# A change to a kernel

A Trainium2 kernel in Tile for eight cores. Each change is traced through the code before it is run; then its result is given, and at the end why.

## The inputs

From the reference program:

~~~python
kernel_name = 'mk_adaln_d1_jaxref_r2_c5599c'
~~~

The reference program's inputs, by name, type and shape, before any split over the cores:

~~~text
L0_attn_u: bfloat16 [4, 2048, 512]
L0_attn_W_omega: bfloat16 [64, 512]
L0_attn_b_omega: bfloat16 [64]
L0_attn_W_zeta: bfloat16 [64, 512]
L0_attn_b_zeta: bfloat16 [64]
L0_attn_W_B: bfloat16 [128, 512]
L0_attn_b_B: bfloat16 [128]
L0_attn_C: bfloat16 [512, 128]
L0_attn_D_mat: bfloat16 [512, 512]
L0_ffn_W_r: bfloat16 [512, 512]
L0_ffn_W_k: bfloat16 [512, 512]
L0_ffn_W_v: bfloat16 [512, 512]
L0_ffn_mu_r: bfloat16 [512]
L0_ffn_mu_k: bfloat16 [512]
L0_c: bfloat16 [4, 512]
L0_wmod: bfloat16 [512, 3072]
~~~

## The kernel

This version passes the check below.

~~~python
import contextlib
import numpy as np
import concourse.bass as bass
import concourse.tile as tile
from concourse import mybir
from concourse.libnrt import PhysicalAddress
from concourse.replica_groups import logical_to_physical_core_id
from concourse.kernels.custom_comms.operand import get_peer_info
BF = mybir.dt.bfloat16
F32 = mybir.dt.float32
AF = mybir.ActivationFunctionType
ALU = mybir.AluOpType
ET = mybir.EngineType
POS = [0, 4, 2, 6, 1, 5, 3, 7]
INV = [POS.index(j) for j in range(8)]
GROUP = [list(range(8))]
def input_shard_spec():
    return {
        "L0_c": (("core_a", "core_b"), None),
        "L0_attn_u": (("core_a", "core_b"), "hbm", None),
    }
def physical(arm, rank):
    base = arm.logical - arm.logical % 8
    return PhysicalAddress.from_phys(logical_to_physical_core_id(base + rank, arm.node_id_4), node_id=arm.node_id_4)
def bc(ap, axis, n):
    sh = list(ap.shape)
    sh.insert(axis, n)
    return ap.unsqueeze(axis).to_broadcast(sh)
def kernel(tc, ins, outs):
    nc = tc.nc
    V, A, G, T_ = nc.vector, nc.scalar, nc.gpsimd, nc.tensor
    out = outs[0][:].rearrange("b t d -> (b t) d")
    usl = ins["L0_attn_u"][:].rearrange("b t d -> (b t) d").rearrange("(p j) d -> p j d", j=8)
    tab = np.zeros((8, 128, 8), np.float32)
    for r in range(1, 8, 2):
        tab[r, :, r - 1] = 1.0
    ident_d = nc.inline_tensor(np.eye(128, dtype=np.float32), name="ident_tab")
    tab_d = nc.inline_tensor(tab.reshape(8 * 128, 8), name="rank_tab")
    es = contextlib.ExitStack()
    P = es.enter_context(tc.tile_pool(name="sb", bufs=1))
    W = es.enter_context(tc.tile_pool(name="work", bufs=3))
    PS = es.enter_context(tc.tile_pool(name="ps", bufs=1, space=bass.MemoryType.PSUM))
    recvb = P.tile([128, 7, 8, 512], BF, name="recvb")
    flat = recvb[:].rearrange("p r j d -> p (r j d)")
    wmod = flat[:, 0:12288].rearrange("p (k n) -> p k n", k=4)
    dnat = flat[:, 12288:14336].rearrange("p (k n) -> p k n", k=4)
    wnat = {nm: flat[:, 14336 + 2048 * i : 16384 + 2048 * i].rearrange("p (k n) -> p k n", k=4) for i, nm in enumerate(("W_r", "W_k", "W_v"))}
    cnat = flat[:, 20480:20992].rearrange("p (k c m) -> p k c m", k=4, c=2)
    wp = flat[:, 20992:21504]
    wb = flat[:, 21504:22016]
    cdup = flat[:, 22016:23040].rearrange("p (k c a m) -> p k c a m", k=4, c=2, a=2)
    x = P.tile([128, 8, 512], BF, name="x")
    identf = P.tile([128, 128], F32, name="identf")
    c4 = P.tile([4, 128], BF, name="c4")
    brow = P.tile([4, 64], BF, name="brow")
    mrow = P.tile([8, 128], BF, name="mrow")
    rtab = P.tile([128, 8], F32, name="rtab")
    wm = ins["L0_wmod"][:, :].rearrange("(k p) n -> p k n", p=128)
    def nat(nm):
        return ins[nm][:, :].rearrange("(k p) e -> p k e", p=128)
    epst = P.tile([128, 1], F32, name="epst")
    dum = P.tile([128, 4], F32, name="dum")
    G.memset(epst[:], 1e-5)
    nc.sync.dma_start(out=x[:, 0::4, :], in_=usl[:, 0::4, :])
    A.dma_start(out=c4[:], in_=ins["L0_c"][:, :].rearrange("a (k p) -> (a k) p", p=128))
    A.dma_start(out=x[:, 2::4, :], in_=usl[:, 2::4, :])
    A.activation(dum[:, 0:1], epst[:], AF.Sigmoid)
    nc.sync.dma_start(out=identf[:], in_=ident_d[:, :])
    nc.sync.dma_start(out=x[:, 1::4, :], in_=usl[:, 1::4, :])
    nc.sync.dma_start(out=x[:, 3::4, :], in_=usl[:, 3::4, :])
    for k in range(0, 4, 2):
        nc.sync.dma_start(out=wmod[:, k : k + 2, 0:1024], in_=wm[:, k : k + 2, 0:1024])
    nc.sync.dma_start(out=wp[0:64, :], in_=ins["L0_attn_W_omega"][:, :])
    nc.sync.dma_start(out=wp[64:128, :], in_=ins["L0_attn_W_zeta"][:, :])
    nc.sync.dma_start(out=wb[:], in_=ins["L0_attn_W_B"][:, :])
    nc.sync.dma_start(out=wmod[:, :, 1024:1536], in_=wm[:, :, 1024:1536])
    nc.sync.dma_start(out=dnat[:], in_=nat("L0_attn_D_mat"))
    nc.sync.dma_start(out=cnat[:], in_=ins["L0_attn_C"][:, :].rearrange("(k p) (c m) -> p k c m", p=128, c=2))
    nc.sync.dma_start(out=mrow[0:4, :], in_=ins["L0_ffn_mu_r"][:].rearrange("(k p) -> k p", p=128))
    nc.sync.dma_start(out=mrow[4:8, :], in_=ins["L0_ffn_mu_k"][:].rearrange("(k p) -> k p", p=128))
    nc.sync.dma_start(out=wnat["W_k"][:], in_=nat("L0_ffn_W_k"))
    nc.sync.dma_start(out=wnat["W_r"][:], in_=nat("L0_ffn_W_r"))
    nc.sync.dma_start(out=wmod[:, :, 1536:3072], in_=wm[:, :, 1536:3072])
    nc.sync.dma_start(out=wnat["W_v"][:], in_=nat("L0_ffn_W_v"))
    nc.sync.dma_start(out=rtab[:], in_=tab_d[bass.ds(nc.sync.partition_id() * 128, 128), :])
    man = es.enter_context(contextlib.ExitStack())
    man.enter_context(tc.manual_schedule())
    sg = P.tile([4, 128], F32, name="sg")
    sc = P.tile([4, 128], BF, name="sc")
    ka = P.tile([128, 3, 2, 64], BF, name="ka")
    kb = P.tile([128, 3, 2, 64], BF, name="kb")
    shl = P.tile([64, 192], F32, name="shl")
    TT_ = P.tile([128, 3, 2, 2, 65], BF, name="TT")
    mhalf = P.tile([128, 2], F32, name="mhalf")
    ident = P.tile([128, 128], BF, name="ident")
    A.activation(sg[:], c4[:], AF.Sigmoid)
    A.activation(dum[:, 3:4], epst[:], AF.Abs_reciprocal_sqrt)
    A.dma_start(out=brow[0:1, :], in_=ins["L0_attn_b_omega"][:].unsqueeze(0))
    A.dma_start(out=brow[1:2, :], in_=ins["L0_attn_b_zeta"][:].unsqueeze(0))
    A.dma_start(out=brow[2:4, :], in_=ins["L0_attn_b_B"][:].rearrange("(a m) -> a m", a=2))
    G.memset(mhalf[:], -0.5)
    G.memset(shl[:], 0.0)
    G.tensor_mul(sc[:], sg[:], c4[:])
    G.tensor_copy(ident[:], identf[:])
    G.tensor_copy(shl[:, 64:128], identf[0:64, 0:64])
    for t in (ka, kb):
        G.memset(t[:, :, :, 0:32], 0.0)
        G.memset(t[:, 0, 0, 0:32], 1.0)
        G.memset(t[:, 1, 1, 0:32], 1.0)
    G.memset(TT_[:, :, :, 1, 64:65], 0.0)
    def rstd(dst, var):
        G.tensor_scalar(dst, var, 1e-5, None, ALU.add)
        G.tensor_tensor(dst, dst, mhalf[:, 0 : dst.shape[1]], ALU.pow)
    xn = P.tile([128, 8, 512], BF, name="xn", tag="xn")
    mv1 = P.tile([128, 8, 2], F32, name="mv1")
    rs1 = P.tile([128, 8], F32, name="rs1")
    nm1 = P.tile([128, 8], F32, name="nm1")
    scT = P.tile([128, 4], BF, name="scT")
    modc = P.tile([128, 6, 4], F32, name="modc")
    cols = P.tile([128, 12], F32, name="cols")
    wpT = P.tile([128, 2, 4, 128], BF, name="wpT")
    hT = P.tile([128, 4, 8, 128], BF, name="hT")
    def stats(q):
        for j in (q, q + 4):
            st = W.tile([128, 6], F32, name="st")
            V.bn_stats(st[:], x[:, j, :])
            V.bn_aggr(mv1[:, j, :], st[:])
        A.activation(rs1[:, q::4], mv1[:, q::4, 1], AF.Abs_reciprocal_sqrt, bias=epst[:])
    def normalise(q, engines):
        V.scalar_tensor_tensor(nm1[:, q::4], mv1[:, q::4, 0], -1.0, rs1[:, q::4], ALU.mult, ALU.mult)
        for j, eng in zip((q, q + 4), engines):
            if eng is A:
                A.activation(xn[:, j, :], x[:, j, :], AF.Identity, bias=nm1[:, j : j + 1], scale=rs1[:, j : j + 1])
            else:
                V.tensor_scalar(xn[:, j, :], x[:, j, :], rs1[:, j : j + 1], nm1[:, j : j + 1], ALU.mult, ALU.add)
    def mod_mm(vs):
        pm = PS.tile([128, 24], F32, name="pm", tag="small", bufs=1)
        for v in vs:
            for b in range(4):
                for k in range(4):
                    T_.matmul(pm[:, v * 4 + b : v * 4 + b + 1], wmod[:, k, v * 512 + b * 128 : v * 512 + (b + 1) * 128], scT[:, k : k + 1], start=(k == 0), stop=(k == 3))
        lo, hi = vs[0], vs[-1] + 1
        return modc[:, lo:hi, :], pm[:, lo * 4 : hi * 4].rearrange("p (a b) -> p a b", b=4)
    def gate(v):
        t = W.tile([128, 4], F32, name="gt")
        m = W.tile([128, 4], F32, name="gm_")
        G.tensor_scalar(t[:], modc[:, v, :], 0.0, 2.0, ALU.is_ge, ALU.mult)
        G.tensor_scalar(t[:], t[:], -1.0, None, ALU.add)
        G.tensor_mul(m[:], modc[:, v, :], t[:])
        G.tensor_scalar(m[:], m[:], 0.25, None, ALU.max)
        G.tensor_mul(modc[:, v, :], m[:], t[:])
    def transposes(src, tag="pt", bufs=3):
        pt = PS.tile([128, 128 * len(src)], BF, name="pt", tag=tag, bufs=bufs)
        for i, s_ in enumerate(src):
            T_.transpose(pt[:, i * 128 : (i + 1) * 128], s_, ident[:])
        return pt
    def x_transposes(g):
        return [transposes([xn[:, POS[g * 4 + i], k * 128 : (k + 1) * 128] for k in (kk, kk + 1) for i in range(4)]) for kk in (0, 2)]
    def evacuate(g, pts):
        for k in range(4):
            dst = hT[:, k, g * 4 : g * 4 + 4, :]
            src = pts[k // 2][:, (k % 2) * 512 : (k % 2) * 512 + 512].rearrange("p (j t) -> p j t", j=4)
            if k % 2 == 0:
                A.activation(dst, src, AF.Identity, bias=modc[:, 0, k : k + 1], scale=modc[:, 1, k : k + 1])
            else:
                V.tensor_scalar(dst, src, modc[:, 1, k : k + 1], modc[:, 0, k : k + 1], ALU.mult, ALU.add)
    pj = {}
    def project(g):
        for nm, i, lo in (("om", 0, 0), ("fz", 1, 0), ("fy", 1, 64), ("ze", 0, 64)):
            if g == 0:
                pj[nm] = PS.tile([128, 512], F32, name="p_" + nm, tag="mm", bufs=4)
            for k in range(4):
                for h in range(2):
                    T_.matmul(pj[nm][h * 64 : h * 64 + 64, g * 256 : g * 256 + 256], wpT[:, i, k, lo : lo + 64], hT[:, k, g * 4 : g * 4 + 4, h * 64 : h * 64 + 64], start=(k == 0), stop=(k == 3), skip_group_check=True)
    def keep_warm(n, rhs):
        pw = PS.tile([128, 512], F32, name="pw", tag="mm", bufs=4)
        for _ in range(n):
            T_.matmul(pw[:], ident[:], rhs, start=True, stop=True)
    stats(0)
    ptc = PS.tile([128, 4], BF, name="ptc", tag="small", bufs=1)
    T_.transpose(ptc[:], sc[:], ident[0:4, 0:4])
    keep_warm(11, x[:, 0, :])
    stats(2)
    V.tensor_copy(scT[:], ptc[:])
    normalise(0, (A, A))
    stats(1)
    normalise(2, (A, A))
    stats(3)
    normalise(1, (V, A))
    dst, src = mod_mm([0, 1])
    V.tensor_copy(dst, src)
    V.tensor_scalar(modc[:, 1, :], modc[:, 1, :], 1.0, None, ALU.add)
    normalise(3, (V, V))
    pts0 = x_transposes(0)
    ptw = transposes([w_[:, k * 128 : (k + 1) * 128] for w_ in (wp, wb) for k in range(4)])
    keep_warm(5, x[:, 0, :])
    V.tensor_copy(wpT[:], ptw[:].rearrange("p (a k d) -> p a k d", a=2, k=4))
    evacuate(0, pts0)
    pb = PS.tile([128, 12], BF, name="pb", tag="small", bufs=1)
    T_.transpose(pb[0:64, 0:4], brow[:], ident[0:4, 0:4])
    T_.transpose(pb[64:128, 0:4], brow[:], ident[0:4, 0:4])
    V.tensor_copy(cols[:, 0:4], pb[:, 0:4])
    V.tensor_scalar(cols[:, 1:2], cols[:, 1:2], -1.0, None, ALU.mult)
    V.tensor_scalar(cols[:, 3:4], cols[:, 3:4], 100.0, None, ALU.mult)
    pts1 = x_transposes(1)
    evacuate(1, pts1)
    A.activation(dum[:, 2:3], epst[:], AF.Softplus)
    project(0)
    project(1)
    dst, src = mod_mm([2])
    d = P.tile([128, 512], F32, name="d")
    om = P.tile([128, 512], F32, name="om")
    omc = P.tile([128, 512], F32, name="omc")
    g = P.tile([128, 512], F32, name="g")
    s = P.tile([128, 512], F32, name="s")
    gb = P.tile([128, 512], BF, name="gb")
    gm = P.tile([128, 512], BF, name="gm")
    a = P.tile([128, 512], BF, name="a")
    F = P.tile([128, 2, 512], BF, name="F")
    X1 = P.tile([128, 3, 2, 256], BF, name="X1")
    pr = P.tile([128, 256], BF, name="pr")
    ta = P.tile([128, 256], BF, name="ta")
    tb = P.tile([128, 2, 256], BF, name="tb")
    tg = P.tile([128, 256], BF, name="tg")
    e, l = slice(0, 256), slice(256, 512)
    for q in (e, l):
        A.activation(om[:, q], pj["om"][:, q], AF.Softplus, bias=cols[:, 0:1])
    A.copy(dst, src)
    A.activation(dum[:, 1:2], om[:, 511:512], AF.Abs_reciprocal_sqrt)
    gate(2)
    V.tensor_scalar(F[:, 0, :], pj["fz"][:], cols[:, 2:3], None, ALU.add)
    V.tensor_scalar(F[:, 1, :], pj["fy"][:], 100.0, cols[:, 3:4], ALU.mult, ALU.add)
    V.tensor_add(tb[:, 1, :], F[:, 0, e], F[:, 1, e])
    for q in (e, l):
        V.tensor_scalar(omc[:, q], om[:, q], 1e-4, 100.0, ALU.max, ALU.min)
        V.scalar_tensor_tensor(g[:, q], omc[:, q], 1e-4, omc[:, q], ALU.mult, ALU.mult)
        A.activation(s[:, q], g[:, q], AF.Abs_reciprocal_sqrt, bias=1.0)
        G.tensor_copy(gb[:, q], g[:, q])
    for q in (e, l):
        A.activation(s[:, q], s[:, q], AF.Square)
        G.tensor_scalar(gm[:, q], g[:, q], -1.0, 1.0, ALU.mult, ALU.add)
    for q in (e, l):
        A.activation(d[:, q], pj["ze"][:, q], AF.Sigmoid, bias=cols[:, 1:2], scale=-1.0)
    A.activation(dum[:, 1:2], d[:, 511:512], AF.Abs_reciprocal_sqrt)
    V.tensor_mul(ta[:], gb[:, l], F[:, 1, e])
    V.tensor_sub(tb[:, 0, :], F[:, 0, e], ta[:])
    V.scalar_tensor_tensor(tg[:], gb[:, e], -1.0, gb[:, l], ALU.mult, ALU.subtract)
    for q in (e, l):
        V.tensor_mul(a[:, q], d[:, q], s[:, q])
    DT = P.tile([128, 4, 512], BF, name="DT")
    CT = P.tile([128, 2, 512], BF, name="CT")
    WT = {}
    def weight(dst, src, scale=False):
        for kk in (0, 2):
            pt = transposes([src[:, b, k * 128 : (k + 1) * 128] for k in (kk, kk + 1) for b in range(4)])
            A.copy(dst[:, kk : kk + 2, :], pt[:].rearrange("p (k n) -> p k n", k=2))
    for nm in ("W_k", "W_r", "W_v"):
        WT[nm] = P.tile([128, 4, 512], BF, name="T" + nm)
    G.tensor_mul(dnat[:], dnat[:], bc(modc[:, 2, :], 2, 512))
    for dup in range(2):
        G.tensor_mul(cdup[:, :, :, dup, :].rearrange("p k c m -> p k c m"), cnat[:], bc(bc(modc[:, 2, :], 2, 2), 3, 64))
    weight(WT["W_k"], wnat["W_k"])
    weight(WT["W_r"], wnat["W_r"])
    weight(DT, dnat)
    pt = transposes([cdup[:, b, cpt].rearrange("p a m -> p (a m)") for cpt in range(2) for b in range(4)])
    A.copy(CT[:, 0, :], pt[:, 0:512])
    A.mul(CT[:, 1, :], pt[:, 512:1024], 0.01)
    x1 = P.tile([128, 8, 512], BF, name="x1")
    n2 = P.tile([128, 8, 512], BF, name="n2", tag="xn")
    h2 = P.tile([128, 4, 9, 128], BF, name="h2")
    yps = {}
    def attn_pre(j, tag="mm", bufs=4):
        ps = yps[j] = PS.tile([128, 512], F32, name="y", tag=tag, bufs=bufs)
        for k in range(4):
            T_.matmul(ps[:], hT[:, k, INV[j], :], DT[:, k, :], start=(k == 0), stop=False, skip_group_check=True)
        T_.matmul(ps[:], ident[:], x[:, j, :], start=False, stop=False, skip_group_check=True)
    dst, src = mod_mm([3, 4, 5])
    A.copy(dst, src)
    G.tensor_scalar(modc[:, 4, :], modc[:, 4, :], 1.0, None, ALU.add)
    gate(5)
    pb2 = PS.tile([128, 8], BF, name="pb2", tag="small", bufs=1)
    T_.transpose(pb2[:], mrow[:], ident[0:8, 0:8])
    A.copy(cols[:, 4:12], pb2[:])
    G.tensor_mul(wnat["W_v"][:], wnat["W_v"][:], bc(modc[:, 5, :], 2, 512))
    for j in (3, 4):
        attn_pre(j)
    def combine(dst, x1, x2, n):
        pd = P.tile([128, 2, 3, 2, n], BF, name="pd", tag="pd")
        for k in range(2):
            V.tensor_mul(pd[:, k], bc(x2[:, k], 1, 3), bc(x1[:, :, k], 2, 2))
        V.tensor_add(pd[:, 0, 2], pd[:, 0, 2], x2[:, 2])
        V.tensor_add(dst, pd[:, 0], pd[:, 1])
    V.tensor_mul(pr[:], a[:, e], a[:, l])
    V.tensor_scalar(X1[:, 0, 1, :], pr[:], 2.0, None, ALU.mult)
    V.tensor_mul(tb[:], tb[:], bc(a[:, l], 1, 2))
    V.tensor_add(X1[:, 2], tb[:], F[:, :, l])
    V.tensor_mul(X1[:, 0, 0, :], pr[:], gm[:, l])
    V.tensor_mul(X1[:, 1, 1, :], pr[:], gm[:, e])
    V.tensor_mul(X1[:, 1, 0, :], tg[:], pr[:])
    X2 = P.tile([128, 3, 2, 128], BF, name="X2")
    X3 = P.tile([128, 3, 2, 64], BF, name="X3")
    combine(X2[:], X1[:, :, :, 0:128], X1[:, :, :, 128:256], 128)
    combine(X3[:], X2[:, :, :, 0:64], X2[:, :, :, 64:128], 64)
    combine(ka[:, :, :, 32:64], X3[:, :, :, 0:64:2], X3[:, :, :, 1:64:2], 32)
    fin, nxt = ka, kb
    for sh in (1, 2, 4, 8, 16):
        combine(nxt[:, :, :, 32:64], fin[:, :, :, 32 - sh : 64 - sh], fin[:, :, :, 32:64], 32)
        fin, nxt = nxt, fin
    topf = P.tile([128, 6], F32, name="topf")
    V.tensor_copy(topf[:], fin[:, :, :, 63].rearrange("p c r -> p (c r)"))
    ph = PS.tile([64, 6], F32, name="ph", tag="small", bufs=1)
    T_.matmul(ph[:], identf[:, 64:128], topf[:], start=True, stop=True)
    weight(WT["W_v"], wnat["W_v"])
    for j in (5, 7):
        attn_pre(j)
    hi = P.tile([64, 6], F32, name="hi")
    V.tensor_copy(hi[:], ph[:])
    def affine(dst, m, st_, nm):
        t1 = P.tile([64, 2], F32, name="af" + nm)
        V.scalar_tensor_tensor(t1[:], m[:, 0:2], st_[:, 0:1], m[:, 4:6], ALU.mult, ALU.add)
        V.scalar_tensor_tensor(dst, m[:, 2:4], st_[:, 1:2], t1[:], ALU.mult, ALU.add)
    lo_ = topf[0:64, :]
    tot = P.tile([64, 2], F32, name="tot")
    affine(tot[:], hi[:], lo_[:, 4:6], "t")
    every = P.tile([64, 8, 2], F32, name="every")
    with tc.collective(replica_groups=GROUP, shared_outs=[every[:]], sems=1) as cc:
        (recv,) = cc.sems
        inc = cc.remote_dma_broadcast_einops(every[:], tot[:], remote_sem=recv, repeat="R p f -> S p R f")
        V.tensor_copy(TT_[:, :, :, 0, 0:65:2], fin[:, :, :, 31:64])
        combine(TT_[:, :, :, 0, 1:64:2], fin[:, :, :, 31:63], X3[:, :, :, 0:64:2], 32)
        combine(TT_[:, :, :, 1, 0:64], TT_[:, :, :, 0, 0:64], X2[:, :, :, 0:64], 64)
        cc.wait_inc(recv, inc, acquire=[every[:]])
    cin = P.tile([64, 2], F32, name="cin")
    ev = P.tile([64, 2, 8], F32, name="ev")
    V.tensor_mul(ev[:], every[:].rearrange("p r f -> p f r"), bc(rtab[0:64, :], 1, 2))
    V.tensor_reduce(cin[:], ev[:], axis=mybir.AxisListType.X, op=ALU.add)
    ini1 = P.tile([64, 2], F32, name="ini1")
    affine(ini1[:], lo_, cin[:], "i")
    pini = PS.tile([128, 2], F32, name="pini", tag="small", bufs=1)
    T_.matmul(pini[:], shl[:, 64:192], cin[:], start=True, stop=False)
    T_.matmul(pini[:], shl[:, 0:128], ini1[:], start=False, stop=True)
    ini = P.tile([128, 2], F32, name="ini")
    V.tensor_copy(ini[:], pini[:])
    S = P.tile([128, 2, 8, 64], BF, name="S")
    X7 = P.tile([128, 2, 64], BF, name="X7")
    t2 = P.tile([128, 2, 2, 64], F32, name="t2")
    t3 = P.tile([128, 2, 64], F32, name="t3")
    gsl = lambda t, lo_c, n: t[:, :, lo_c : lo_c + n, :].rearrange("p r a c -> p r (a c)")
    def leaf(p0):
        c0 = slice(p0 * 64, p0 * 64 + 128)
        sp = gsl(S, p0, 2)
        tl = W.tile([128, 128], BF, name="tl", bufs=2)
        ul = W.tile([128, 2, 128], BF, name="ul", bufs=2)
        V.tensor_mul(tl[:], gb[:, c0], sp[:, 1])
        V.tensor_add(ul[:, 1, :], sp[:, 0], sp[:, 1])
        V.tensor_sub(ul[:, 0, :], sp[:, 0], tl[:])
        V.tensor_mul(ul[:], ul[:], bc(a[:, c0], 1, 2))
        V.tensor_add(gsl(S, p0 + 4, 2), ul[:], F[:, :, c0])
    def attn_state(j):
        if j not in yps:
            attn_pre(j)
        ps = yps[j]
        for cpt in range(2):
            for h in range(2):
                sl = slice(h * 64, h * 64 + 64)
                lh = X7[sl, cpt, :] if j == 7 else S[sl, cpt, INV[j + 1], :]
                T_.matmul(ps[sl, :], lh, CT[sl, cpt, :], start=False, stop=(cpt == 1), skip_group_check=True)
    def x1_out(j):
        A.copy(x1[:, j, :], yps[j][:])
    mv2 = P.tile([128, 8, 2], F32, name="mv2")
    rs2 = P.tile([128, 8], F32, name="rs2")
    def ln2_stats(j, on_pool=False):
        st = W.tile([128, 6], F32, name="st2")
        V.bn_stats(st[:], x1[:, j, :])
        V.bn_aggr(mv2[:, j, :], st[:])
        if on_pool:
            rstd(rs2[:, j : j + 1], mv2[:, j, 1:2])
        else:
            A.activation(rs2[:, j : j + 1], mv2[:, j, 1:2], AF.Abs_reciprocal_sqrt, bias=epst[:])
    def ln2(j):
        V.tensor_scalar(n2[:, j, :], x1[:, j, :], mv2[:, j, 0:1], rs2[:, j : j + 1], ALU.subtract, ALU.mult)
    def h2_transposes(js):
        return [transposes([n2[:, j, k * 128 : (k + 1) * 128] for k in (kk, kk + 1) for j in js]) for kk in (0, 2)]
    def h2_evacuate(js, pts, vector=()):
        n = len(js)
        for k in range(4):
            dst = h2[:, k, js[0] + 1 : js[0] + 1 + n, :]
            src = pts[k // 2][:, (k % 2) * n * 128 : (k % 2 + 1) * n * 128].rearrange("p (j t) -> p j t", j=n)
            if k not in vector:
                A.activation(dst, src, AF.Identity, bias=modc[:, 3, k : k + 1], scale=modc[:, 4, k : k + 1])
            else:
                V.tensor_scalar(dst, src, modc[:, 4, k : k + 1], modc[:, 3, k : k + 1], ALU.mult, ALU.add)
    xm = {}
    def views(j0):
        return [h2[:, :, b : b + 2, :].rearrange("p k a c -> p k (a c)") for b in (j0 + 1, j0)]
    def mix_k(j0):
        cu, pv = views(j0)
        df = W.tile([128, 4, 256], BF, name="df", bufs=2)
        t = W.tile([128, 4, 256], BF, name="xk", bufs=2)
        u = W.tile([128, 4, 256], BF, name="xr", bufs=2)
        xm[j0] = t, u, df
        for kk in (0, 2):
            ks = slice(kk, kk + 2)
            V.tensor_sub(df[:, ks], cu[:, ks], pv[:, ks])
            for k in (kk, kk + 1):
                V.tensor_scalar(t[:, k, :], df[:, k, :], cols[:, 8 + k : 9 + k], None, ALU.mult)
            V.tensor_add(t[:, ks], t[:, ks], pv[:, ks])
    def mix_rs(j0):
        df, u = xm[j0][2], xm[j0][1]
        for k in range(4):
            A.mul(u[:, k, :], df[:, k, :], cols[:, 4 + k : 5 + k])
    def mix_r(j0, eng=None):
        u = xm[j0][1]
        (eng or G).tensor_add(u[:], u[:], views(j0)[1])
    o = P.tile([128, 8, 512], BF, name="o")
    kTs, rts, pks, prs, pvs = {}, {}, {}, {}, {}
    def k_mm(j0):
        pks[j0] = pk = [PS.tile([128, 2, 256], F32, name="pk", tag="mm", bufs=4) for _ in range(2)]
        for dd in range(4):
            for k in range(4):
                T_.matmul(pk[dd // 2][:, dd % 2, :], WT["W_k"][:, k, dd * 128 : (dd + 1) * 128], xm[j0][0][:, k, :], start=(k == 0), stop=(k == 3), skip_group_check=True)
    def k_out(j0):
        kT = kTs[j0] = W.tile([128, 4, 256], BF, name="kT", bufs=2)
        for d2 in range(2):
            kr = W.tile([128, 2, 256], BF, name="kr")
            A.activation(kr[:], pks[j0][d2][:], AF.Relu)
            V.tensor_mul(kT[:, 2 * d2 : 2 * d2 + 2, :], kr[:], kr[:])
    def r_mm(j0):
        for i in range(2):
            pr_ = prs[j0 + i] = PS.tile([128, 512], F32, name="pr_", tag="mm", bufs=4)
            for k in range(4):
                T_.matmul(pr_[:], xm[j0][1][:, k, i * 128 : (i + 1) * 128], WT["W_r"][:, k, :], start=(k == 0), stop=(k == 3))
    def r_out(j0):
        for j in (j0, j0 + 1):
            r = rts[j] = W.tile([128, 512], BF, name="r")
            A.activation(r[:], prs[j][:], AF.Sigmoid)
    def v_mm(j0):
        for i in range(2):
            pv_ = pvs[j0 + i] = PS.tile([128, 512], F32, name="pv_", tag="mm", bufs=4)
            for k in range(4):
                T_.matmul(pv_[:], kTs[j0][:, k, i * 128 : (i + 1) * 128], WT["W_v"][:, k, :], start=(k == 0), stop=(k == 3))
    def v_out(j0, eng):
        for j in (j0, j0 + 1):
            rv = W.tile([128, 512], BF, name="rv")
            V.tensor_mul(rv[:], rts[j][:], pvs[j][:])
            eng.tensor_add(o[:, j, :], rv[:], x1[:, j, :])
    V.scalar_tensor_tensor(t2[:], TT_[:, 0, :, :, 0:64], ini[:, 0:1], TT_[:, 2, :, :, 0:64], ALU.mult, ALU.add)
    V.scalar_tensor_tensor(S[:, :, 0:2, :], TT_[:, 1, :, :, 0:64], ini[:, 1:2], t2[:], ALU.mult, ALU.add)
    attn_state(3)
    x1_out(3)
    leaf(0)
    attn_state(4)
    x1_out(4)
    dn = P.tile([128, 2, 2, 128], BF, name="dn")
    V.tensor_mul(dn[:], X1[:, 0:2, :, 0:128], bc(gsl(S, 0, 2), 2, 2))
    V.tensor_add(dn[:, 0], dn[:, 0], dn[:, 1])
    V.tensor_add(gsl(S, 2, 2), dn[:, 0], X1[:, 2, :, 0:128])
    attn_state(5)
    x1_out(5)
    attn_state(1)
    ln2_stats(3)
    ln2_stats(4)
    ln2(3)
    x1_out(1)
    ln2_stats(5)
    ln2(4)
    V.scalar_tensor_tensor(t3[:], TT_[:, 0, :, 0, 1:65], ini[:, 0:1], TT_[:, 2, :, 0, 1:65], ALU.mult, ALU.add)
    ln2(5)
    A.activation(dum[:, 0:1], rs2[:, 5:6], AF.Sigmoid)
    pts = h2_transposes((3, 4, 5))
    V.scalar_tensor_tensor(X7[:], TT_[:, 1, :, 0, 1:65], ini[:, 1:2], t3[:], ALU.mult, ALU.add)
    leaf(2)
    h2_evacuate((3, 4, 5), pts, (1, 3))
    attn_state(7)
    x1_out(7)
    attn_pre(6, "pt", 3)
    attn_state(6)
    attn_state(2)
    mix_k(4)
    mix_rs(4)
    mix_r(4, V)
    x1_out(6)
    x1_out(2)
    ln2_stats(7, True)
    ln2_stats(6, True)
    k_mm(4)
    r_mm(4)
    ln2(7)
    ln2(6)
    k_out(4)
    ln2_stats(1, True)
    ln2_stats(2, True)
    pts = h2_transposes((6, 7))
    h2_evacuate((6, 7), pts, (1, 3))
    v_mm(4)
    r_out(4)
    attn_state(0)
    hl = P.tile([128, 4], BF, name="hl")
    ev2 = P.tile([128, 8, 4], BF, name="ev2")
    G.tensor_copy(hl[:], h2[:, :, 8, 127])
    with tc.collective(replica_groups=GROUP, shared_outs=[ev2[:]], sems=1) as cc:
        (recv2,) = cc.sems
        inc2 = cc.remote_dma_broadcast_einops(ev2[:], hl[:], remote_sem=recv2, repeat="R p f -> S p R f")
        mix_k(6)
        mix_rs(6)
        mix_r(6)
        x1_out(0)
        v_out(4, G)
        ln2(1)
        ln2(2)
        ln2_stats(0, True)
        k_mm(6)
        cc.wait_inc(recv2, inc2, acquire=[ev2[:]])
    sel = P.tile([128, 4, 8], F32, name="sel")
    selr = P.tile([128, 4], F32, name="selr")
    pairs = [4, 6, 2, 0]
    def rows(lo, n, j0, w):
        return out[lo * 1024 : (lo + n) * 1024, :].rearrange("(r p j) d -> p r j d", r=n, j=8)[:, :, j0 : j0 + w, :]
    with tc.collective(replica_groups=GROUP, shared_outs=[recvb[:]], sems=4) as cc:
        def gather(arm, q):
            inc = 0
            for s in range(1, 8):
                inc += bin(get_peer_info(physical(arm, s), arm.pa).peer_dma_mask).count("1")
            j0 = pairs[q]
            cc.wait_inc(cc.sems[q], inc, acquire=[recvb[:, :, j0 : j0 + 2, :]])
            nc.sync.dma_start(out=rows(1, 7, j0, 2).rearrange("p r j d -> p r (j d)"), in_=recvb[:, :, j0 : j0 + 2, :].rearrange("p r j d -> p r (j d)"))
        def ship(q):
            j0 = pairs[q]
            for arm in tc.SwitchCoreId([ET.Pool, ET.SP], n=256):
                rank = arm.logical % 8
                if rank:
                    pi = get_peer_info(arm.pa, physical(arm, 0))
                    cc.remote_dma(recvb[:, rank - 1, j0 : j0 + 2, :], o[:, j0 : j0 + 2, :], remote_sem=cc.sems[q], pid=pi.peer_pid, routing_id=pi.peer_routing_id, dma_engine_mask=pi.peer_dma_mask)
                else:
                    if q == 0:
                        cc.wait_entry_barrier(synchronizes=[recvb[:]])
                    if q > 0:
                        gather(arm, q - 1)
                    nc.sync.dma_start(out=rows(0, 1, j0, 2)[:, 0], in_=o[:, j0 : j0 + 2, :])
                    if q == 3:
                        gather(arm, q)
        ship(0)
        G.tensor_copy(h2[:, :, 0, 1:128], h2[:, :, 8, 0:127])
        k_out(6)
        ln2(0)
        r_mm(6)
        pts = h2_transposes((0, 1, 2))
        h2_evacuate((0, 1, 2), pts, (1, 3))
        v_mm(6)
        r_out(6)
        mix_k(2)
        mix_rs(2)
        mix_r(2)
        v_out(6, G)
        k_mm(2)
        ship(1)
        V.tensor_mul(sel[:], ev2[:].rearrange("p r f -> p f r"), bc(rtab[:], 1, 4))
        V.tensor_reduce(selr[:], sel[:], axis=mybir.AxisListType.X, op=ALU.add)
        V.tensor_copy(h2[:, :, 0, 0], selr[:])
        k_out(2)
        r_mm(2)
        mix_k(0)
        mix_rs(0)
        mix_r(0)
        r_out(2)
        v_mm(2)
        k_mm(0)
        v_out(2, G)
        k_out(0)
        r_mm(0)
        r_out(0)
        ship(2)
        v_mm(0)
        v_out(0, V)
        ship(3)
    man.close()
    es.close()
~~~

## The check

Each version is built for the chip and then run in the instruction-level simulator with its race detector on. The run must end, and the outputs must be finite and agree with the reference within bounds. A version can fail by a data race, a semaphore race, a deadlock, NaN or inf, wrong values, a read of memory that it has not written, or a refusal by the build. The simulator fills memory that was never written with NaN and refuses most reads of bytes that still belong to an earlier tile. Tile gives a tile its slot at its first write; tiles of one tag take their slots in the order in which the code first writes them, while other ready work may be reordered; a deadlock over slots is found when the kernel is built. The race detector takes semaphore waits and drains, with what follows from them, as order. Queue order serves between TensorE's matmuls and transposes, except in the row-tile case below; on another engine it does not order a compute instruction's write after an earlier compute instruction's read, whatever the distance. It also counts as data races, when nothing orders them, two engines on one PSUM bank and 32-partition quadrant, reads included; two matmuls from different row tiles of one tiling mode into one bank and quadrant; and two Pool instructions in which different Q7 cores both read or both write the same 16 partitions, the cores being counted from each operand's start partition. A wait on an engine's compute instruction covers its earlier compute instructions. Most reads of SBUF or PSUM bytes last written under another tensor's name are refused, padding included.

## Change 1, to the kernel above

~~~diff
--- before.py
+++ after.py
@@ -89,7 +89,9 @@
     sc = P.tile([4, 128], BF, name="sc")
     ka = P.tile([128, 3, 2, 64], BF, name="ka")
     kb = P.tile([128, 3, 2, 64], BF, name="kb")
-    shl = P.tile([64, 192], F32, name="shl")
+    shl = P.tile([64, 128], F32, name="shl")
+    qid = P.tile([128, 6], F32, name="qid")
+    dupl = P.tile([128, 128], F32, name="dupl")
     TT_ = P.tile([128, 3, 2, 2, 65], BF, name="TT")
     mhalf = P.tile([128, 2], F32, name="mhalf")
     ident = P.tile([128, 128], BF, name="ident")
@@ -103,6 +105,12 @@
     G.tensor_mul(sc[:], sg[:], c4[:])
     G.tensor_copy(ident[:], identf[:])
     G.tensor_copy(shl[:, 64:128], identf[0:64, 0:64])
+    for hs in (slice(0, 64), slice(64, 128)):
+        for hd in (slice(0, 64), slice(64, 128)):
+            G.tensor_copy(dupl[hs, hd], identf[hs, hs])
+    G.memset(qid[:], 0.0)
+    G.memset(qid[0:64, 0:1], 1.0)
+    G.memset(qid[0:64, 3:4], 1.0)
     for t in (ka, kb):
         G.memset(t[:, :, :, 0:32], 0.0)
         G.memset(t[:, 0, 0, 0:32], 1.0)
@@ -225,23 +233,25 @@
     e, l = slice(0, 256), slice(256, 512)
     for q in (e, l):
         A.activation(om[:, q], pj["om"][:, q], AF.Softplus, bias=cols[:, 0:1])
+    A.activation(dum[:, 1:2], om[:, 511:512], AF.Sigmoid)
+    for q in (e, l):
+        A.activation(d[:, q], pj["ze"][:, q], AF.Sigmoid, bias=cols[:, 1:2], scale=-1.0)
+    for q in (e, l):
+        A.activation(F[:, 0, q], pj["fz"][:, q], AF.Identity, bias=cols[:, 2:3])
     A.copy(dst, src)
-    A.activation(dum[:, 1:2], om[:, 511:512], AF.Abs_reciprocal_sqrt)
-    gate(2)
-    V.tensor_scalar(F[:, 0, :], pj["fz"][:], cols[:, 2:3], None, ALU.add)
-    V.tensor_scalar(F[:, 1, :], pj["fy"][:], 100.0, cols[:, 3:4], ALU.mult, ALU.add)
-    V.tensor_add(tb[:, 1, :], F[:, 0, e], F[:, 1, e])
+    A.activation(dum[:, 1:2], F[:, 0, 511:512], AF.Abs_reciprocal_sqrt)
     for q in (e, l):
         V.tensor_scalar(omc[:, q], om[:, q], 1e-4, 100.0, ALU.max, ALU.min)
         V.scalar_tensor_tensor(g[:, q], omc[:, q], 1e-4, omc[:, q], ALU.mult, ALU.mult)
-        A.activation(s[:, q], g[:, q], AF.Abs_reciprocal_sqrt, bias=1.0)
         G.tensor_copy(gb[:, q], g[:, q])
     for q in (e, l):
-        A.activation(s[:, q], s[:, q], AF.Square)
+        V.tensor_scalar(s[:, q], g[:, q], 1.0, None, ALU.add)
         G.tensor_scalar(gm[:, q], g[:, q], -1.0, 1.0, ALU.mult, ALU.add)
-    for q in (e, l):
-        A.activation(d[:, q], pj["ze"][:, q], AF.Sigmoid, bias=cols[:, 1:2], scale=-1.0)
-    A.activation(dum[:, 1:2], d[:, 511:512], AF.Abs_reciprocal_sqrt)
+    gate(2)
+    V.tensor_scalar(F[:, 1, :], pj["fy"][:], 100.0, cols[:, 3:4], ALU.mult, ALU.add)
+    for q in (e, l):
+        V.reciprocal(s[:, q], s[:, q])
+    V.tensor_add(tb[:, 1, :], F[:, 0, e], F[:, 1, e])
     V.tensor_mul(ta[:], gb[:, l], F[:, 1, e])
     V.tensor_sub(tb[:, 0, :], F[:, 0, e], ta[:])
     V.scalar_tensor_tensor(tg[:], gb[:, e], -1.0, gb[:, l], ALU.mult, ALU.subtract)
@@ -308,39 +318,38 @@
         fin, nxt = nxt, fin
     topf = P.tile([128, 6], F32, name="topf")
     V.tensor_copy(topf[:], fin[:, :, :, 63].rearrange("p c r -> p (c r)"))
-    ph = PS.tile([64, 6], F32, name="ph", tag="small", bufs=1)
-    T_.matmul(ph[:], identf[:, 64:128], topf[:], start=True, stop=True)
-    weight(WT["W_v"], wnat["W_v"])
-    for j in (5, 7):
-        attn_pre(j)
-    hi = P.tile([64, 6], F32, name="hi")
-    V.tensor_copy(hi[:], ph[:])
+    every = P.tile([128, 8, 6], F32, name="every")
+    Q = P.tile([128, 6], F32, name="Q")
     def affine(dst, m, st_, nm):
-        t1 = P.tile([64, 2], F32, name="af" + nm)
+        t1 = P.tile([128, 2], F32, name="af" + nm)
         V.scalar_tensor_tensor(t1[:], m[:, 0:2], st_[:, 0:1], m[:, 4:6], ALU.mult, ALU.add)
         V.scalar_tensor_tensor(dst, m[:, 2:4], st_[:, 1:2], t1[:], ALU.mult, ALU.add)
-    lo_ = topf[0:64, :]
-    tot = P.tile([64, 2], F32, name="tot")
-    affine(tot[:], hi[:], lo_[:, 4:6], "t")
-    every = P.tile([64, 8, 2], F32, name="every")
     with tc.collective(replica_groups=GROUP, shared_outs=[every[:]], sems=1) as cc:
         (recv,) = cc.sems
-        inc = cc.remote_dma_broadcast_einops(every[:], tot[:], remote_sem=recv, repeat="R p f -> S p R f")
+        inc = cc.remote_dma_broadcast_einops(every[:], topf[:], remote_sem=recv, repeat="R p f -> S p R f")
+        pq = PS.tile([128, 6], F32, name="pq", tag="small", bufs=1)
+        T_.matmul(pq[:], shl[:], topf[0:64, :], start=True, stop=True)
+        weight(WT["W_v"], wnat["W_v"])
+        for j in (5, 7):
+            attn_pre(j)
         V.tensor_copy(TT_[:, :, :, 0, 0:65:2], fin[:, :, :, 31:64])
         combine(TT_[:, :, :, 0, 1:64:2], fin[:, :, :, 31:63], X3[:, :, :, 0:64:2], 32)
+        V.tensor_add(Q[:], pq[:], qid[:])
         combine(TT_[:, :, :, 1, 0:64], TT_[:, :, :, 0, 0:64], X2[:, :, :, 0:64], 64)
         cc.wait_inc(recv, inc, acquire=[every[:]])
-    cin = P.tile([64, 2], F32, name="cin")
-    ev = P.tile([64, 2, 8], F32, name="ev")
-    V.tensor_mul(ev[:], every[:].rearrange("p r f -> p f r"), bc(rtab[0:64, :], 1, 2))
-    V.tensor_reduce(cin[:], ev[:], axis=mybir.AxisListType.X, op=ALU.add)
-    ini1 = P.tile([64, 2], F32, name="ini1")
-    affine(ini1[:], lo_, cin[:], "i")
-    pini = PS.tile([128, 2], F32, name="pini", tag="small", bufs=1)
-    T_.matmul(pini[:], shl[:, 64:192], cin[:], start=True, stop=False)
-    T_.matmul(pini[:], shl[:, 0:128], ini1[:], start=False, stop=True)
+    before = P.tile([128, 6], F32, name="before")
+    ev = P.tile([128, 6, 8], F32, name="ev")
+    V.tensor_mul(ev[:], every[:].rearrange("p r f -> p f r"), bc(rtab[:], 1, 6))
+    V.tensor_reduce(before[:], ev[:], axis=mybir.AxisListType.X, op=ALU.add)
+    pini = PS.tile([128, 8], F32, name="pini", tag="small", bufs=1)
+    T_.matmul(pini[:, 0:6], dupl[64:128, :], before[64:128, :], start=True, stop=True)
+    T_.matmul(pini[:, 6:8], dupl[0:64, :], before[0:64, 4:6], start=True, stop=True)
+    bef = P.tile([128, 8], F32, name="bef")
+    V.tensor_copy(bef[:], pini[:])
+    cin = P.tile([128, 2], F32, name="cin")
+    affine(cin[:], bef[:], bef[:, 6:8], "t")
     ini = P.tile([128, 2], F32, name="ini")
-    V.tensor_copy(ini[:], pini[:])
+    affine(ini[:], Q[:], cin[:], "i")
     S = P.tile([128, 2, 8, 64], BF, name="S")
     X7 = P.tile([128, 2, 64], BF, name="X7")
     t2 = P.tile([128, 2, 2, 64], F32, name="t2")
@@ -505,7 +514,7 @@
         mix_rs(6)
         mix_r(6)
         x1_out(0)
-        v_out(4, G)
+        v_out(4, V)
         ln2(1)
         ln2(2)
         ln2_stats(0, True)
@@ -516,30 +525,27 @@
     pairs = [4, 6, 2, 0]
     def rows(lo, n, j0, w):
         return out[lo * 1024 : (lo + n) * 1024, :].rearrange("(r p j) d -> p r j d", r=n, j=8)[:, :, j0 : j0 + w, :]
-    with tc.collective(replica_groups=GROUP, shared_outs=[recvb[:]], sems=4) as cc:
-        def gather(arm, q):
+    with tc.collective(replica_groups=GROUP, shared_outs=[recvb[:]], sems=8) as cc:
+        def gather(arm, j):
             inc = 0
             for s in range(1, 8):
                 inc += bin(get_peer_info(physical(arm, s), arm.pa).peer_dma_mask).count("1")
-            j0 = pairs[q]
-            cc.wait_inc(cc.sems[q], inc, acquire=[recvb[:, :, j0 : j0 + 2, :]])
-            nc.sync.dma_start(out=rows(1, 7, j0, 2).rearrange("p r j d -> p r (j d)"), in_=recvb[:, :, j0 : j0 + 2, :].rearrange("p r j d -> p r (j d)"))
-        def ship(q):
-            j0 = pairs[q]
+            cc.wait_inc(cc.sems[j], inc, acquire=[recvb[:, :, j, :]])
+            nc.sync.dma_start(out=rows(1, 7, j, 1)[:, :, 0, :], in_=recvb[:, :, j, :])
+        def ship(j0, n):
             for arm in tc.SwitchCoreId([ET.Pool, ET.SP], n=256):
                 rank = arm.logical % 8
                 if rank:
                     pi = get_peer_info(arm.pa, physical(arm, 0))
-                    cc.remote_dma(recvb[:, rank - 1, j0 : j0 + 2, :], o[:, j0 : j0 + 2, :], remote_sem=cc.sems[q], pid=pi.peer_pid, routing_id=pi.peer_routing_id, dma_engine_mask=pi.peer_dma_mask)
+                    for j in range(j0, j0 + n):
+                        cc.remote_dma(recvb[:, rank - 1, j, :], o[:, j, :], remote_sem=cc.sems[j], pid=pi.peer_pid, routing_id=pi.peer_routing_id, dma_engine_mask=pi.peer_dma_mask)
                 else:
-                    if q == 0:
+                    if j0 == pairs[0]:
                         cc.wait_entry_barrier(synchronizes=[recvb[:]])
-                    if q > 0:
-                        gather(arm, q - 1)
-                    nc.sync.dma_start(out=rows(0, 1, j0, 2)[:, 0], in_=o[:, j0 : j0 + 2, :])
-                    if q == 3:
-                        gather(arm, q)
-        ship(0)
+                    nc.sync.dma_start(out=rows(0, 1, j0, n)[:, 0], in_=o[:, j0 : j0 + n, :])
+                    for j in range(j0, j0 + n):
+                        gather(arm, j)
+        ship(4, 2)
         G.tensor_copy(h2[:, :, 0, 1:128], h2[:, :, 8, 0:127])
         k_out(6)
         ln2(0)
@@ -551,9 +557,9 @@
         mix_k(2)
         mix_rs(2)
         mix_r(2)
-        v_out(6, G)
+        v_out(6, V)
         k_mm(2)
-        ship(1)
+        ship(6, 2)
         V.tensor_mul(sel[:], ev2[:].rearrange("p r f -> p f r"), bc(rtab[:], 1, 4))
         V.tensor_reduce(selr[:], sel[:], axis=mybir.AxisListType.X, op=ALU.add)
         V.tensor_copy(h2[:, :, 0, 0], selr[:])
@@ -565,13 +571,13 @@
         r_out(2)
         v_mm(2)
         k_mm(0)
-        v_out(2, G)
+        v_out(2, V)
         k_out(0)
         r_mm(0)
         r_out(0)
-        ship(2)
+        ship(2, 2)
         v_mm(0)
         v_out(0, V)
-        ship(3)
+        ship(0, 2)
     man.close()
     es.close()
~~~

### Trace

1. The hunks in order.
 - Allocation: `shl` shrinks to [64,128] F32; `qid` [128,6] F32 and `dupl` [128,128] F32 are new.
 - Pool setup: four `G.tensor_copy(dupl[hs, hd], identf[hs, hs])` and three memsets on `qid`.
 - Gate section: sigmoid `d` moves up, `F[:, 0]` moves to ScalarE, `s` becomes add plus `V.reciprocal`, and `gate(2)` moves down.
 - Scan carry: `ph`, `hi`, `tot`, `lo_` go; `every` becomes [128,8,6]; `topf` is broadcast; `pq` and `pini` [128,8] use tag "small"; `Q`, `before`, `bef` are new.
 - `v_out(4/6/2, V)` replaces G.
 - Output: eight semaphores, one per row block j; `gather` moves into the same `ship`; `ship(j0, n)`.

2. `shl` and `Q`. `G.memset(shl[:], 0.0)` and `G.tensor_copy(shl[:, 64:128], identf[0:64, 0:64])` fill all 128 columns. The product `pq` is shl.T @ topf[0:64]: rows 0..63 are 0, and row 64+k is topf[k]. `qid` is zero except columns 0 and 3 on partitions 0..63. With the (c r) layout, columns 0 and 3 are the diagonal of the 2x2 map, so `Q` is the identity on the low half and the low half's map on the high half. No old user of columns 128:192 remains, since both old `pini` matmuls are removed. Values are right.

3. `dupl` writes on Pool. For hs = 0:64 the operands start at partition 0, so core 0 serves 0..15. For hs = 64:128 both operands start at partition 64. The check counts cores from each operand's start partition, so core 0 serves partitions 64..79 here. The earlier `G.tensor_copy(ident[:], identf[:])` starts at 0, and core 4 serves 64..79 there. Do two different cores touch the same 16 partitions of `identf`? Yes: both instructions read identf[64:80, 64:128], core 4 in one and core 0 in the other. Two reads create no data dependency between them. The Trainium skill's GPSIMD page says consecutive Pool instructions are not a barrier between cores. By the check's stated rule this is a possible data race, of the read-read kind. The writes to `dupl` hit disjoint bytes among the four copies.

4. Gate section. `F[:, 0, q]` is an Identity ACTIVATE reading `pj["fz"]` with bias `cols[:, 2:3]`, legal for ScalarE from PSUM into SBUF bf16. `fy` is in another "mm" bank, so VectorE reading it does not meet ScalarE in one bank. The dummy `dum[:, 1:2]` reads `F[:, 0, 511:512]`, written just before. `s = 1/(1+g)` equals the old squared reciprocal root. In-place `V.reciprocal(s[:, q], s[:, q])` follows its writer through Tile's dependency. `d` is written before `V.tensor_mul(a[:, q], d[:, q], s[:, q])`. `gate(2)` needs modc[:, 2] from `A.copy(dst, src)`, and the dnat and cdup multiplies on Pool still come after it. No cycle: nothing ahead of that copy waits for Pool's gate.

5. Broadcast. `every` [128,8,6] with repeat "R p f -> S p R f" takes `topf` [128,6]; the shapes fit. `topf` is written by VectorE before the send. `wait_inc(recv, inc, acquire=[every[:]])` stands before `V.tensor_mul(ev[:], ...)`. `bc(rtab[:], 1, 6)` is [128,6,8], matching `ev`. `rtab` is fully loaded on 128 partitions.

6. Slots in PSUM. The "small" tag's order is pb2, pq, pini. `pb2` is read by `A.copy(cols[:, 4:12], pb2[:])` before `pq` needs its slot; `pq` is read by `V.tensor_add(Q[:], pq[:], qid[:])`, issued before `before` is formed. Moving `weight(WT["W_v"])` and `attn_pre(5)`, `attn_pre(7)` into the collective keeps the mm order 3, 4, 5, 7; the four `pj` tiles are all read by then. Banks total 1 + 4 + 3 = 8. No slot cycle appears.

7. The `pini` matmuls:
 `T_.matmul(pini[:, 0:6], dupl[64:128, :], before[64:128, :], start=True, stop=True)`
 `T_.matmul(pini[:, 6:8], dupl[0:64, :], before[0:64, 4:6], start=True, stop=True)`
 Arithmetic first: dupl[64+k, m] is 1 where m mod 64 = k, so columns 0..5 carry the previous rank's high-half map on every partition, and columns 6..7 carry its low-half offset. Then `cin` is high(low offset), and `ini` is Q applied to it, as before. The second start=True clears bits, not data, and neither group accumulates, so the values stand.
 Now the array position. The first has K = 64 from SBUF partition 64, so row tile 64. The second has K = 64 from partition 0, so row tile 0. Both have M = 128, so one tiling mode, and both write partitions 0..127 of the one 2 KiB bank of `pini`. Are they in different quadrants? No: M = 128 covers all four in each. Is there a wait between them? Both depend on `before`, which VectorE completed earlier, and on `dupl`; the second matmul consumes nothing that the first produces. Tile leaves two TensorE instructions to queue order. The Trainium skill's PSUM page says different row tiles cannot access the same bank at the same time and that software must synchronise them, and it measured the collision error. Disjoint columns do not help, because the hazard is the bank and quadrant.

8. Comparison with accesses kept. `attn_state` also uses row tiles 0 and 64, but writes `ps[sl, :]`, so h = 0 goes to partitions 0..63 and h = 1 to 64..127: different quadrants. The removed `pini` pair used 64-partition operands starting at 0 both times: one row tile. So the unordered pair in step 7 is new.

9. Output. For j in 4, 5, then 6, 7, then 2, 3, then 0, 1, each sender uses `cc.sems[j]`, and rank 0 waits on `cc.sems[j]` for the sum over seven senders. One send per sender and semaphore makes the count met by exactly these increments. Destination `recvb[:, rank - 1, j, :]` lies in the acquired slice. The entry barrier is tested by `j0 == pairs[0]`, 4 == 4, in the first ship. Rank 0 now blocks in `gather` inside the same ship, but no sender needs anything from rank 0 after the barrier, so no ring of waits closes.

10. `v_out(…, V)`: VectorE writes `o[:, j, :]` from `rv` and `x1`, all SBUF, and the shipping DMA depends on it. Three fewer Pool adds remove no semaphore. SBUF growth is about 1 KiB, with no sign of a limit nearby.

11. Weighing. The arithmetic, slots and semaphores hold. The two `pini` matmuls from row tiles 64 and 0 into all quadrants of one bank, with nothing between them, are present on every schedule. The Pool read of `identf` from start partition 64 comes earlier in time and would be of the same class if nothing orders it, though a read-read overlap. The forecast is a data race, most surely at `pini`.

Verdict before the run: it fails with a data race (chance of passing: 5 in 100).

### Result

The version failed with a data race.

~~~text
concourse.bass_interp.WorkerRaceCondition: Worker process crashed during simulation: 2 (exit code 1), 3 (exit code 1), 4 (exit code 1), 5 (exit code 1), 6 (exit code 1), 7 (exit code 1), 8 (exit code 1)
Worker 2 raised bass_rust.PsumBankConflict: PSUM bank conflict (core 1): PE WRITE(pini_737) and the earlier PE WRITE(pini_737) both use PSUM bank 0, partitions 0-31, and nothing orders them: the earlier instruction is PE instruction #626 and engine PE is only synchronized with PE instructions through #573. PSUM collision: two Tensor Engine matmuls from different row tiles (stationary operands at SBUF partitions 64 and 0, tiling mode 64x128) write the same PSUM bank quadrant (partitions 0-127 and 0-127) without ordering. The PE array runs different row tiles of one tiling mode concurrently; on  [cut]
Prior Instruction I-738 :  PE Matmult wait:S[DVE_88]>=101 out=[dt.float32@pini_737_set:[[8, 128], [1, 6]]] in=[dt.float32@before_733_set+384:[[6, 64], [1, 6]], dt.float32@dupl_145_set+8192:[[128, 64], [1, 128]]] start_tensor_calc=True stop_tensor_calc=True tile_size=(64, 128) tile_position=(64, 0)  layer=timed_kernel
Current Instruction I-739 :  PE Matmult out=[dt.float32@pini_737_set+6:[[8, 128], [1, 2]]] in=[dt.float32@before_733_set+4:[[6, 64], [1, 2]], dt.float32@dupl_145_set:[[128, 64], [1, 128]]] start_tensor_calc=True stop_tensor_calc=True tile_size=(64, 128) tile_position=(0, 0)  update:S[PE_88]+=12 layer=timed_kernel
Prior Instruction Traceback:
File "kernel.py", line 345, in kernel
T_.matmul(pini[:, 0:6], dupl[64:128, :], before[64:128, :], start=True, stop=True)
Current Instruction Traceback:
File "kernel.py", line 346, in tile_own_c622447
~~~

## Trying a fix

Step 7 found it: I-738 and I-739 write `pini_737`, bank 0, from row tiles 64 and 0, mode 64x128, unordered. The message is cut. One K=128 matmul over half-zeroed `before` removes the pair. Step 3's unreported Pool overlap on `identf` goes too, through adds starting at partition 0.

~~~diff
--- before.py
+++ after.py
@@ -106,7 +106,8 @@
     G.tensor_copy(ident[:], identf[:])
     G.tensor_copy(shl[:, 64:128], identf[0:64, 0:64])
-    for hs in (slice(0, 64), slice(64, 128)):
-        for hd in (slice(0, 64), slice(64, 128)):
-            G.tensor_copy(dupl[hs, hd], identf[hs, hs])
+    for hd in (slice(0, 64), slice(64, 128)):
+        G.tensor_add(dupl[:, hd], identf[:, 0:64], identf[:, 64:128])
+    before = P.tile([128, 8], F32, name="before")
+    G.memset(before[:], 0.0)
     G.memset(qid[:], 0.0)
     G.memset(qid[0:64, 0:1], 1.0)
@@ -338,11 +339,10 @@
         combine(TT_[:, :, :, 1, 0:64], TT_[:, :, :, 0, 0:64], X2[:, :, :, 0:64], 64)
         cc.wait_inc(recv, inc, acquire=[every[:]])
-    before = P.tile([128, 6], F32, name="before")
     ev = P.tile([128, 6, 8], F32, name="ev")
     V.tensor_mul(ev[:], every[:].rearrange("p r f -> p f r"), bc(rtab[:], 1, 6))
-    V.tensor_reduce(before[:], ev[:], axis=mybir.AxisListType.X, op=ALU.add)
+    V.tensor_reduce(before[64:128, 0:6], ev[64:128], axis=mybir.AxisListType.X, op=ALU.add)
+    V.tensor_reduce(before[0:64, 6:8], ev[0:64, 4:6, :], axis=mybir.AxisListType.X, op=ALU.add)
     pini = PS.tile([128, 8], F32, name="pini", tag="small", bufs=1)
-    T_.matmul(pini[:, 0:6], dupl[64:128, :], before[64:128, :], start=True, stop=True)
-    T_.matmul(pini[:, 6:8], dupl[0:64, :], before[0:64, 4:6], start=True, stop=True)
+    T_.matmul(pini[:], dupl[:], before[:], start=True, stop=True)
     bef = P.tile([128, 8], F32, name="bef")
     V.tensor_copy(bef[:], pini[:])
~~~

A single matmul writes `pini`, so no second row tile remains. Columns 0 to 5 have zeros in the low half and columns 6 and 7 zeros in the high half, which leaves the same eight sums. `before` grows by 8 bytes per partition and is zeroed once on Pool before VectorE fills it. The adds yield the same `dupl`. The remaining risk is a fault in the output section that the stop at `pini` hid. Chance of passing: 85 in 100.

The patched version passed the check.

The pass confirms that one K=128 matmul into `pini` removes the collision and keeps the outputs within bounds, and that no output fault was hidden; the patched version was not run on a chip. The patch cures the fault and gives up none of the change, merging two products into one. No run tested the `tensor_add` hunk alone, so its need is not proven.

## Why change 1 failed

Queue order does not serve between TensorE matmuls from different row tiles of one tiling mode into one PSUM bank and quadrant: the check states this, and the Trainium skill's PSUM page leaves the ordering to software. Before the change, both `pini` matmuls used one row tile, where queue order serves. On the chip, that page measured error 1004 at four or more columns per matmul and silently wrong sums at one or two.

The trace in hindsight. The deciding step is 7.

Step 3 counts the cores rightly, but its "possible data race" was not there in the failing run: the `pini` matmul reads `dupl`, so the copies had run by then, and nothing was reported at them. The message names only `pini`, and the patched version no longer holds the pair: its adds start at partition 0, so its pass says nothing about the copies that they replaced.

Step 9 is too strong in "Rank 0 now blocks in `gather`": `cc.wait_inc` only declares the count and holds no engine, and what waits is the later DMA that reads the acquired slice of `recvb`. Its conclusion that no ring of waits closes is not contradicted.

Step 10 miscounts twice. Each `v_out` call makes two adds, so the three changed calls take six adds off Pool, not three. The SBUF growth is a little over half a KiB per partition, not "about 1 KiB": `dupl` adds 512 bytes, `shl` gives back 256, `every` and `ev` add 128 each, and the rest is small. Neither error touches the verdict.

To carry over. When a change adds matmuls with fewer than 128 contraction rows, compare the start partitions of their stationary operands: two different row tiles of one tiling mode writing one PSUM bank and quadrant need a wait or an explicit drain between them, even on disjoint columns.
